# A change to a kernel

A Trainium2 kernel in raw Bass. Each change is traced through the code before it is run; then its result is given, and at the end why.

## The inputs

From the reference program:

~~~python
kernel_name = 'mk_recurrent_d2_jaxref_r8_2ba5a2'
~~~

The reference program's inputs, by name, type and shape:

~~~text
L0_attn_x: float32 [2, 1024, 128]
L0_attn_Wq: float32 [128, 128]
L0_attn_bq: float32 [128]
L0_attn_Wk: float32 [128, 128]
L0_attn_bk: float32 [128]
L0_attn_Wv: float32 [128, 128]
L0_attn_bv: float32 [128]
L0_attn_Wp: float32 [128, 128]
L0_attn_bp: float32 [128]
L0_attn_bias_table: float32 [249, 16]
L0_attn_temperature: float32 [1]
L0_ffn_router_w: float32 [8, 128]
L0_ffn_expert_bias: float32 [8]
L0_ffn_w1: float32 [8, 256, 128]
L0_ffn_w3: float32 [8, 256, 128]
L0_ffn_w2: float32 [8, 128, 256]
L0_ffn_sw1: float32 [2, 256, 128]
L0_ffn_sw3: float32 [2, 256, 128]
L0_ffn_sw2: float32 [2, 128, 256]
L1_attn_W_Q: float32 [128, 128]
L1_attn_W_K: float32 [128, 128]
L1_attn_W_V: float32 [128, 128]
L1_attn_W_O: float32 [128, 128]
L1_ffn_ln1_w: float32 [128]
L1_ffn_ln1_b: float32 [128]
L1_ffn_ln2_w: float32 [128]
L1_ffn_ln2_b: float32 [128]
L1_ffn_smha_sim: float32 [128, 8]
L1_ffn_smha_gates: float32 [8]
L1_ffn_q_proj: float32 [8, 128, 128]
L1_ffn_k_proj: float32 [8, 128, 128]
L1_ffn_v_proj: float32 [8, 128, 128]
L1_ffn_o_proj: float32 [8, 128, 128]
L1_ffn_moe_sim: float32 [128, 8]
L1_ffn_moe_gates: float32 [8]
L1_ffn_w1: float32 [8, 128, 128]
L1_ffn_w2: float32 [8, 128, 128]
~~~

## The kernel

This version passes the check below. Parts that the changes do not touch are left out, as marked.

~~~python
import math
from contextlib import ExitStack
import concourse.bass as bass
from concourse import mybir
F32 = mybir.dt.float32
BF16 = mybir.dt.bfloat16
ALU = mybir.AluOpType
ACT = mybir.ActivationFunctionType
AX = mybir.AxisListType
P = 128
C = 128
BATCH, SEQ = 2, 1024
TOK = BATCH * SEQ
NT = TOK // P
NC = TOK // 512
HEADS, HD = 16, 8
HG = 4
NG = HEADS // HG
GROUPS = BATCH * NG
KT = SEQ // P
PARTS = 3
STACK = PARTS * PARTS * HD
HID = 256
EXP = 8
FFN_SEQ = EXP + 2
REL = 249
DREV = 384
NEG = -1.0e30
LN_EPS = 1e-5
class Chain:
    def __init__(self, eng, sem):
        self.eng, self.sem, self.n, self.term = eng, sem, 0, 0
    def link(self, ins):
        self.n += 1
        ins.then_inc(self.sem, 1)
        self.eng.wait_ge(self.sem, self.term + self.n)
    def enter(self, it, per):
        self.start, self.per, self.term = self.n, per, it * per
    def leave(self, iters):
        assert self.n - self.start == self.per, (self.n - self.start, self.per)
        self.n, self.term = self.start + self.per * iters, 0
def t_steps(layer):
    if layer == 0:
        return [(h, k, 0) for h in range(2) for k in range(KT)]
    return [(h, k, max(0, k - 4 * h) * P) for h in range(2) for k in range(4 * h + 4)]
def s_units(layer):
    order = list(range(2, KT)) + [0, 1]
    return [(j, q, SEQ if layer == 0 else (q + 1) * P) for q in order for j in range(HG)]
def ring_plan(layer, carry, s_phase, t_phase):
    steps = t_steps(layer)
    n = len(steps)
    plan = [[] for _ in range(n)]
    first_of_half1 = next(i for i, s in enumerate(steps) if s[0] == 1)
    if carry:
        plan[1].append(("R", 1))
    if t_phase:
        plan[first_of_half1 + 1].append(("R", 0))
    if s_phase:
        units = s_units(layer)
        span = n - 2 if t_phase else n
        total, done, at = sum(u[2] for u in units), 0, 0
        for u in units:
            while at < span - 1 and done >= total * (at + 1) / span:
                at += 1
            plan[at].append(("S", u))
            done += u[2]
        plan[span - 1].append(("M",))
    return plan
def block_net(nc, a, out):
    ctx = ExitStack()
    with ctx:
        def sb(name, shape, dt=F32):
            return ctx.enter_context(nc.sbuf_tensor(name, shape, dt))
        def sem(name):
            return ctx.enter_context(nc.semaphore(name))
        def dram(name, shape, dt):
            return nc.dram_tensor(name, shape, dt).ap()
# ... lines 78 to 81 left out
        PS = ctx.enter_context(nc.psum_tensor("PS", [P, 8 * 512], F32))
        def bank(n, lo=0, hi=512):
            return PS[:, n * 512 + lo:n * 512 + hi]
        xT = sb("xT", [P, TOK])
# ... lines 86 to 89 left out
        sel = sb("sel", [P, P])
# ... lines 91 to 99 left out
        router = sb("router", [P, 3, EXP])
        simsq = sb("simsq", [P, 2, EXP])
        cols = sb("cols", [P, 10])
        bvb = sb("bvb", [P, C])
        erow = sb("erow", [P, 3, EXP])
        small = sb("small", [P, 10, NT])
        gl = sb("gl", [P, 3, 160])
        combT = sb("combT", [P, P])
        mx = sb("mx", [P, HG * KT])
        mres = sb("mres", [HG * KT, P])
        mrow = sb("mrow", [HG * KT, PARTS, P], BF16)
        fw = sb("fw", [P, 6 * 1024])
        arena = sb("arena", [P, 144 * 256])
        def at(kib, size):
            return arena[:, kib * 256:(kib + size) * 256]
        def bf(kib, size):
            return at(kib, size).bitcast(BF16)
        stack = {n: bf(k, 16).rearrange("p (s j t) -> p s j t", s=2, j=HG)
                 for n, k in (("Sq", 0), ("Sk", 16), ("Tq", 32), ("Tk", 48))}
        V = at(64, 8).rearrange("p (g k c) -> p g k c", g=GROUPS, k=KT)
# ... lines 120 to 122 left out
        Osb = at(96, 4).rearrange("p (s q) -> p s q", s=2)
        OT = at(100, 32).rearrange("p (g q) -> p g q", g=GROUPS)
# ... lines 125 to 153 left out
        PT = at(128, 16).rearrange("p (k q) -> p k q", k=KT)
# ... lines 155 to 172 left out
        qk_stored = [sem(f"qk_stored{l}") for l in range(2)]
        drev_ready, drev_stored = sem("drev_ready"), sem("drev_stored")
        lg_ps, gx_ready, ge_ready, comb_ready, cb_ps, cb_ev = (sem(n) for n in (
            "lg_ps", "gx_ready", "ge_ready", "comb_ready", "cb_ps", "cb_ev"))
        comb_stored = sem("comb_stored")
        sq_ready, gate_exp, gneg = sem("sq_ready"), sem("gate_exp"), sem("gneg")
        f_w = [sem(f"f_w{s}") for s in range(2)]
        f_c = [sem(f"f_c{s}") for s in range(2)]
        h_ps, a_made, g_made, y_done, y_ev = (sem(n) for n in ("h_ps", "a_made", "g_made", "y_done", "y_ev"))
        att = [{n: sem(f"{n}{l}") for n in (
            "ones_set", "s_ld0", "s_ld1", "t_ld0", "t_ld1", "h_ld0", "h_ld1", "m_ld",
            "ring_full", "ring_free", "st_ps", "e_done", "av_done", "o_ev", "m_ready", "ot_done", "v_staged", "pj_ps", "pj_ev")}
            for l in range(2)]
        rw_in, rw2_in = sem("rw_in"), sem("rw2_in")
        x_made, x_used, x_ev, vt_ps, vt_ev = (sem(n) for n in ("x_made", "x_used", "x_ev", "vt_ps", "vt_ev"))
        s1_ps, s1_max, s1_exp, s1_p, pt_ps, pt_ev, o1_ps, o1_ev = (sem(n) for n in (
            "s1_ps", "s1_max", "s1_exp", "s1_p", "pt_ps", "pt_ev", "o1_ps", "o1_ev"))
        ox_made, ox_used, hs_ev = sem("ox_made"), sem("ox_used"), sem("hs_ev")
        i_ps, i_gelu, i_g, i_used, moe_ps, moe_ev = (sem(n) for n in ("i_ps", "i_gelu", "i_g", "i_used", "moe_ps", "moe_ev"))
        fin_silu, fin_x, fin_ps, fin_ev, stored = (sem(n) for n in ("fin_silu", "fin_x", "fin_ps", "fin_ev", "stored"))
        W_LOADS = 28
        NS = [len(t_steps(l)) for l in range(2)]
        UNITS = len(s_units(0)) + 1
        def ring_base(G):
            return UNITS if isinstance(G, int) and G == 0 else (G - 1) * (UNITS + 2) + (2 * UNITS + 1)
        def ring_after_s(G):
            return UNITS if isinstance(G, int) and G == 0 else (G - 1) * (UNITS + 2) + (2 * UNITS + 1)
        def groups(eng, body, chain=None, per=0):
            body(0, 0, False, True)
            with eng.Fori(0, 3) as it:
                if chain:
                    chain.enter(it, per)
                body(it * 2 + 1, 1, True, True)
                body(it * 2 + 2, 0, True, True)
            if chain:
                chain.leave(3)
            body(GROUPS - 1, 1, True, False)
        block = ctx.enter_context(nc.Block())
        @block.sync
        def _(sp):
# ... lines 213 to 217 left out
            for l in range(2):
                for dst, src in ((wq, ("L0_attn_Wq", "L1_WQT")), (wk, ("L0_attn_Wk", "L1_WKT")), (wv, ("L0_attn_Wv", "L1_WVT"))):
                    sp.dma_start(dst[:, l, :], a[src[l]]).then_inc(w_in, 16)
                    n += 1
                w_v = a[("L0_attn_Wp", "L1_WOT")[l]].rearrange("(g j d) c -> j d g c", g=NG, j=HG)
                for j in range(HG):
                    sp.dma_start(wo[32 * j:32 * j + HD, l, :, :], w_v[j]).then_inc(w_in, 16)
                    n += 1
            for k, name in enumerate(("router_T", "L1_ffn_smha_sim", "L1_ffn_moe_sim")):
# ... lines 227 to 242 left out
            def store_qk(l):
                for which, sp32, dr, order in ((0, qsp, q_dram[l], (0, 1, 2, 0, 1)), (1, ksp, k_dram[l], (0, 1, 2))):
                    sp.wait_ge(split_done, 2 * l + which + 1)
                    for n_, part in enumerate(order):
                        for b in range(BATCH):
                            dst = dr[b * NG:(b + 1) * NG, :, n_, :, :].rearrange("g j d t -> (g j) d t")
                            sp.dma_start(dst, sp32[:, part, b * SEQ:(b + 1) * SEQ]).then_inc(qk_stored[l], 16)
            def load_stack(l, which, G, parity):
                ld = att[l][f"{which.lower()}_ld{parity}"]
                for j in range(HG):
                    for name, dr, np_, step in (("q", q_dram[l], PARTS + 2, 1), ("k", k_dram[l], PARTS, 0)):
                        src = bass.AP(tensor=dr.tensor, offset=G * (HG * np_ * HD * SEQ) + j * np_ * HD * SEQ,
                                      ap=[[step * HD * SEQ, PARTS], [SEQ, PARTS * HD], [1, SEQ]])
                        sp.dma_start(stack[which + name][0:STACK, parity, j, :], src).then_inc(ld, 16)
            def load_bias(G, parity):
                for j in range(HG):
                    src = bass.AP(tensor=drev_dram.tensor, offset=G * (HG * PARTS * DREV) + j * PARTS * DREV,
                                  ap=[[1, P], [DREV, PARTS], [1, 256]])
                    sp.dma_start(Hst[:, parity, j, :, :], src).then_inc(att[0][f"h_ld{parity}"], 16)
            def load_max(l, G, parity):
                A = att[l]
                sp.wait_ge(A["m_ready"], G + 1)
                for part in range(PARTS):
                    dst = stack["Tq"][STACK + part:STACK + part + 1, parity, :, :].rearrange("p j (q t) -> p (j q) t", t=P)
                    sp.dma_start(dst, mrow[:, part, :]).then_inc(A["m_ld"], 16)
            def attention_loads(l):
                A = att[l]
                sp.wait_ge(A["ones_set"], 1)
                sp.wait_ge(qk_stored[l], 16 * 16)
                if l == 0:
                    sp.wait_ge(drev_stored, 16 * PARTS * BATCH)
                load_stack(l, "S", 0, 0)
                if l == 0:
                    load_bias(0, 0)
                load_stack(l, "T", 0, 0)
                load_stack(l, "S", 1, 1)
                if l == 0:
                    load_bias(1, 1)
                load_stack(l, "T", 1, 1)
            def attention_feed(l):
                A = att[l]
                NSJ = NS[l] * HG
                def feed(G, parity, first, s_next, t_next):
                    load_max(l, G, parity)
                    if not first and t_next:
                        sp.wait_ge(A["st_ps"], G * NSJ)
                        if l == 0:
                            load_bias(G + 1, 1 - parity)
                    if s_next:
                        sp.wait_ge(A["ring_full"], ring_after_s(G))
                        load_stack(l, "S", G + 2, parity)
                    if not first and t_next:
                        load_stack(l, "T", G + 1, 1 - parity)
                feed(0, 0, True, True, False)
                with sp.Fori(0, 2) as it:
                    feed(it * 2 + 1, 1, False, True, True)
                    feed(it * 2 + 2, 0, False, True, True)
                feed(5, 1, False, True, True)
                feed(6, 0, False, False, True)
                feed(7, 1, False, False, False)
            store_qk(0)
            sp.wait_ge(drev_ready, 1)
            for part in range(PARTS):
                for b in range(BATCH):
                    dst = drev_dram[b * NG:(b + 1) * NG, :, part, :].rearrange("g j n -> (g j) n")
                    sp.dma_start(dst, dpart[:, part, :]).then_inc(drev_stored, 16)
            sp.wait_ge(cb_ev, 1)
            sp.dma_start(comb_dram[0], combT[:, :]).then_inc(comb_stored, 16)
            sp.wait_ge(comb_stored, 16)
            sp.wait_ge(qk_stored[0], 16 * 16)
            comb_rows = comb_dram[0].rearrange("(e t) k -> e (t k)", e=EXP)
            def load_gate(e, slot):
                sp.dma_start(cwb[:, slot, :], comb_rows[e].partition_broadcast(P)).then_inc(f_c[slot], 16)
            load_gate(0, 1)
            def next_expert(n, slot, routed):
                sp.wait_ge(y_done, n * 8 + 8)
                sp.dma_start(fw0[:, slot, 0:768], a["ffn_w"][n + 2]).then_inc(f_w[slot], 16)
                if routed:
                    load_gate(n + 1, slot)
# ... lines 322 to 327 left out
            attention_feed(0)
            sp.wait_ge(y_ev, NC)
            for n_, name in enumerate(("q_proj", "k_proj", "v_proj", "o_proj", "w1", "w2")):
                sp.dma_start(fw[:, n_ * 1024:(n_ + 1) * 1024].rearrange("p (e c) -> p e c", e=EXP),
# ... lines 332 to 337 left out
            sp.wait_ge(comb_stored, 32)
            sp.wait_ge(att[1]["pj_ev"], NC)
            rows = comb_dram[1].rearrange("(e t) k -> e (t k)", e=EXP)
            for e in range(EXP):
# ... lines 342 to 349 left out
            for c in range(NC):
                sp.wait_ge(fin_ev, c + 1)
                sp.dma_start(o_v[:, 4 * c:4 * c + 4, :], otok[:, 4 * c:4 * c + 4, :]).then_inc(stored, 16)
            sp.wait_ge(stored, 16 * NC)
        @block.gpsimd
        def _(pool):
# ... lines 356 to 375 left out
            def attention(l):
                A = att[l]
                if l == 0:
                    pool.wait_ge(split_done, 2)
                    pool.wait_ge(cb_ev, 1)
                else:
                    pool.wait_ge(cb_ev, 2)
                pool.wait_ge(v_ev, 4 * (l + 1))
                own.link(g.memset(Vst[:, :, :, :, :], 0.0))
                own.link(g.memset(Vst[:, :, :, :, HD:HD + 1], 1.0))
                g.memset(stack["Tk"][64:96, :, :, :], 1.0).then_inc(A["ones_set"], 1)
                pool.wait_ge(A["ones_set"], 1)
                def stage(G, parity, carry, s_phase):
                    if carry:
                        pool.wait_ge(A["av_done"], (G - 1) * NS[l])
                    src = V[:, G, :, :].rearrange("p k (j c) -> p k j c", j=HG)
                    g.tensor_copy(Vst[:, parity, :, :, 0:HD], src).then_inc(A["v_staged"], 1)
                groups(pool, stage)
            attention(0)
            attention(1)
        @block.scalar
        def _(act):
            s = nc.scalar
            def copies(first, dst, count_from):
                for c in range(NC):
                    act.wait_ge(tr_ps, count_from + c + 1)
                    s.activation(dst(c), bank(first + c), ACT.Copy).then_inc(tr_ev, 1)
            def split_hi(l):
                for n, (src, dst) in enumerate(((q32, qsp), (k32, ksp))):
                    act.wait_ge(q_ev if n == 0 else k_ev, 4 * (l + 1))
                    s.activation(dst[:, 0, :], src, ACT.Copy).then_inc(hi_done, 1)
                for n, (src, dst) in enumerate(((q32, qsp), (k32, ksp))):
                    act.wait_ge(rest_done, 2 * l + n + 1)
                    s.activation(dst[:, 1, :], src, ACT.Copy).then_inc(mid_done, 1)
            def gate_exps(n):
                act.wait_ge(gx_ready, n)
                s.activation(gated[:, :, :], gated[:, :, :], ACT.Exp).then_inc(ge_ready, 1)
            def attention(l):
                A = att[l]
                steps = t_steps(l)
                n_exp = len(steps) * HG
                def evac(G, half):
                    if half == 0:
                        act.wait_ge(A["av_done"], G * len(steps) + sum(1 for x in steps if x[0] == 0))
                    else:
                        act.wait_ge(A["av_done"], (G + 1) * len(steps))
                    s.activation(Osb[:, half, :], bank(7), ACT.Copy).then_inc(A["o_ev"], 1)
                def body(G, parity, carry, s_phase):
                    first_of_half1 = next(i for i, x in enumerate(steps) if x[0] == 1)
                    for i, (h, kt, off) in enumerate(steps):
                        for j in range(HG):
                            m = HG * i + j
                            act.wait_ge(A["st_ps"], G * n_exp + m + 1)
                            if i >= 2:
                                act.wait_ge(A["av_done"], G * len(steps) + i - 1)
                            elif carry:
                                act.wait_ge(A["av_done"], G * len(steps) + i - 1)
                            w = 512 - off
                            s.activation(Pr[:, m % 8, 0:w], bank(4 + m % 3, 0, w), ACT.Exp).then_inc(A["e_done"], 1)
                        if i == 0 and carry:
                            act.wait_ge(A["ring_free"], ring_base(G))
                            evac(G - 1, 1)
                        if i == first_of_half1:
                            if carry:
                                act.wait_ge(A["ring_free"], ring_base(G))
                            evac(G, 0)
                groups(act, body)
                act.wait_ge(A["ring_free"], ring_base(GROUPS - 1) + 2)
                evac(GROUPS - 1, 1)
            def root_var(n):
                act.wait_ge(var_ready, n)
                s.activation(small[:, 2, :], small[:, 1, :], ACT.Sqrt).then_inc(rstd_ready, 1)
            def root_squares(n):
                act.wait_ge(ss_ready, n)
                s.activation(gl[:, n, 128:152], gl[:, n, 128:152], ACT.Sqrt).then_inc(norm_ready, 1)
# ... lines 451 to 460 left out
            s.activation(gl[:, 0, 0:2 * EXP], erow[:, 1:3, :].rearrange("p a e -> p (a e)"), ACT.Exp, scale=-1.0).then_inc(gate_exp, 1)
            def silu_units(n_term, base):
                for u in range(8):
                    act.wait_ge(h_ps, n_term + base + u + 1)
                    if not (isinstance(n_term, int) and base + u < 2):
                        act.wait_ge(g_made, n_term + base + u - 1)
                    s.activation(fa[:, u % 2, :], bank(2 * (u % 2)), ACT.Silu).then_inc(a_made, 1)
            silu_units(0, 0)
# ... lines 469 to 473 left out
            for c in range(NC):
                s.activation(n1T[:, 512 * c:512 * (c + 1)], bank(4 + c), ACT.Silu).then_inc(y_ev, 1)
            attention(0)
            copies(4, lambda c: xtok[:, 4 * c:4 * c + 4, :].rearrange("p t c -> p (t c)"), 8)
# ... lines 478 to 492 left out
            for c in range(NC):
                act.wait_ge(att[1]["pj_ps"], c + 1)
                if c == 0:
                    act.wait_ge(att[1]["v_staged"], GROUPS)
                s.activation(sT1[:, 512 * c:512 * (c + 1)], bank(c), ACT.Copy).then_inc(att[1]["pj_ev"], 1)
            with act.Fori(0, BATCH) as b:
                act.wait_ge(x_used, b * EXP + EXP)
# ... lines 500 to 534 left out
        def _(dve):
            own = Chain(dve, dve_own)
            v = nc.vector
            mean, var, rs, dd = small[:, 0, :], small[:, 1, :], small[:, 2, :], small[:, 3, :]
            def layer_norm(n, src, dst, ready=None):
                for t in range(NT):
                    if ready and t % 4 == 0:
# ... lines 542 to 557 left out
            def split_rest(l):
                for n, (src, dst) in enumerate(((q32, qsp), (k32, ksp))):
                    dve.wait_ge(hi_done, 2 * l + n + 1)
                    v.tensor_tensor(src, src, dst[:, 0, :], ALU.subtract).then_inc(rest_done, 1)
                for n, (src, dst) in enumerate(((q32, qsp), (k32, ksp))):
                    dve.wait_ge(mid_done, 2 * l + n + 1)
                    v.tensor_tensor(dst[:, 2, :], src, dst[:, 1, :], ALU.subtract).then_inc(split_done, 1)
            def per_token(x):
                return x.unsqueeze(2).to_broadcast([P, NT, EXP])
            def per_expert(x):
                return x.unsqueeze(1).to_broadcast([P, NT, EXP])
            def gate(n):
# ... lines 570 to 593 left out
                v.tensor_tensor(comb[:, :, :].rearrange("p e t -> p t e"), gated[:, :, :], per_token(small[:, 9, :]),
                                ALU.mult).then_inc(comb_ready, 1)
                dve.wait_ge(cb_ps, n + 1)
                v.tensor_copy(combT[:, :], bank((1, 5, 5)[n], 0, P)).then_inc(cb_ev, 1)
            def gate_logits(n):
                dve.wait_ge(lg_ps, n + 1)
                v.tensor_copy(gl[:, n, 0:152], bank(4, 0, 152)).then_inc(ss_ready, 1)
                dve.wait_ge(norm_ready, n)
                own.link(v.tensor_scalar(gl[:, n, 128:152], gl[:, n, 128:152], 1e-12, None, ALU.max))
                own.link(v.reciprocal(gl[:, n, 128:152], gl[:, n, 128:152]))
                raw = gl[:, n, 0:128].rearrange("p (t e) -> p t e", e=EXP)
                own.link(v.tensor_tensor(lg[:, :, :], raw, per_token(gl[:, n, 128:144]), ALU.mult))
                own.link(v.tensor_tensor(lg[:, :, :], lg[:, :, :], per_expert(gl[:, n, 144:152]), ALU.mult))
                own.link(v.tensor_tensor(lg[:, :, :], lg[:, :, :], per_expert(erow[:, n, :]), ALU.subtract))
            def attention(l):
                A = att[l]
                def unit(U, parity, what):
                    dve.wait_ge(A["ring_full"], U + 1)
                    lo = 1024 * parity
                    if what[0] == "S":
                        j, q, w = what[1]
                        v.reduce_max(mx[:, j * KT + q:j * KT + q + 1], PS[:, lo:lo + w], axis=AX.X).then_inc(A["ring_free"], 1)
                    elif what[0] == "R":
                        G, half = what[1]
                        dst = OT[:, G, 512 * half:512 * (half + 1)]
                        v.reciprocal(dst, PS[:, lo:lo + 512]).then_inc(A["ring_free"], 1)
                        dve.wait_ge(A["ring_free"], U + 1)
                        v.tensor_tensor(dst, dst, Osb[:, half, :], ALU.mult).then_inc(A["ot_done"], 1)
                    else:
                        G = what[1]
                        n = HG * KT
                        src = PS[0:n, lo:lo + P]
                        if not (isinstance(G, int) and G == 0):
                            dve.wait_ge(A["m_ld"], G * 48)
                        own.link(v.tensor_scalar(mrow[:, 0, :], src, -1.0, None, ALU.mult))
                        v.scalar_tensor_tensor(mres[:, :], src, -1.0, mrow[:, 0, :], ALU.mult, ALU.subtract).then_inc(A["ring_free"], 1)
                        dve.wait_ge(A["ring_free"], U + 1)
                        own.link(v.tensor_copy(mrow[:, 1, :], mres[:, :]))
                        v.tensor_tensor(mrow[:, 2, :], mres[:, :], mrow[:, 1, :], ALU.subtract).then_inc(A["m_ready"], 1)
                def units(G, U, parity, plan):
                    n = 0
                    for step in plan:
                        for what in step:
                            if what[0] == "R":
                                what = ("R", (G - 1 if what[1] else G, what[1]))
                            if what[0] == "M":
                                what = ("M", G + 1)
                            unit(U + n, (parity + n) % 2, what)
                            n += 1
                def body(G, parity, carry, s_phase):
                    base = ring_base(G)
                    base_parity = ring_base(2 - parity if carry else 0) % 2
                    units(G, base, base_parity, ring_plan(l, carry, s_phase, True))
                units(-1, 0, 0, ring_plan(l, False, True, False))
                groups(dve, body, own, 4)
                last = ring_base(GROUPS - 1) + 2
                unit(last, last % 2, ("R", (GROUPS - 1, 1)))
            def x_ready(c):
                dve.wait_ge(x_in[c], 16)
            layer_norm(1, xtok, ztok, x_ready)
            dve.wait_ge(w_in, 16 * (W_LOADS + 1))
            own.link(v.tensor_scalar(qscale, temp, 0.1, 10.0, ALU.max, ALU.min))
            own.link(v.tensor_scalar(qscale, qscale, math.sqrt(C), None, ALU.mult))
            own.link(v.reciprocal(qscale, qscale))
            for c in range(NC):
                dve.wait_ge(q_ps, c + 1)
                v.tensor_scalar(q32[:, 512 * c:512 * (c + 1)], bank(4 + c), bq, qscale, ALU.add, ALU.mult).then_inc(q_ev, 1)
            def values(l, first):
                for c in range(NC):
                    dve.wait_ge(v_ps, 4 * l + c + 1)
                    b, k0 = c // 2, 4 * (c % 2)
                    dst = V[:, b * NG:(b + 1) * NG, k0:k0 + 4, :].rearrange("p g k c -> p k g c")
                    src = bank(first + c).rearrange("p (k g c) -> p k g c", k=4, g=NG)
                    if l == 0:
                        bias = bvb[:, :].rearrange("p (g c) -> p g c", g=NG).unsqueeze(1).to_broadcast([P, 4, NG, 32])
                        v.tensor_tensor(dst, src, bias, ALU.add).then_inc(v_ev, 1)
                    else:
                        v.tensor_copy(dst, src).then_inc(v_ev, 1)
            values(0, 4)
            split_rest(0)
# ... lines 674 to 688 left out
            own.link(v.reciprocal(erow[:, 1:3, :].rearrange("p a e -> p (a e)"), gl[:, 0, 0:2 * EXP]))
            v.tensor_tensor(simsq[:, :, :], router[:, 1:3, :], router[:, 1:3, :], ALU.mult).then_inc(gneg, 1)
            def ffn_units(n_term, base, slot, routed):
                for u in range(8):
                    U = base + u
# ... lines 694 to 712 left out
            for c in range(NC):
                dve.wait_ge(att[0]["pj_ps"], c + 1)
                part = slice(512 * c, 512 * (c + 1))
                dve.wait_ge(y_ev, c + 1)
                own.link(v.scalar_tensor_tensor(n1T[:, part], bank(c), bp, n1T[:, part], ALU.add, ALU.mult))
                v.tensor_tensor(xT[:, part], xT[:, part], n1T[:, part], ALU.add).then_inc(att[0]["pj_ev"], 1)
            layer_norm(2, xtok, ztok, lambda c: dve.wait_ge(tr_ev, 8 + c + 1))
            dve.wait_ge(z_ready, 8)
            layer_norm(3, ztok, zz)
            for c in range(NC):
                dve.wait_ge(q_ps, 4 + c + 1)
                v.tensor_scalar(q32[:, 512 * c:512 * (c + 1)], bank(c), 1.0 / math.sqrt(HD), None, ALU.mult).then_inc(q_ev, 1)
            values(1, 0)
            split_rest(1)
            gate_logits(1)
            gate(1)
            attention(1)
            dve.wait_ge(att[1]["pj_ev"], NC)
            dve.wait_ge(rw_in, 16 * EXP)
            with dve.Fori(0, BATCH) as b:
                own.enter(b, 16)
                tok = bass.ds(b * SEQ, SEQ)
                for e in range(EXP):
                    if e >= 2:
                        dve.wait_ge(x_used, b * EXP + e - 1)
                    v.tensor_tensor(Xe[:, e % 2, :], n1T[:, tok], rwb[:, e, tok], ALU.mult).then_inc(x_made, 1)
                dve.wait_ge(x_used, b * EXP + EXP)
                for c in range(2):
# ... lines 741 to 760 left out
                for e in range(EXP):
                    if e == 0:
                        dve.wait_ge(o1_ev, b * 2 + 2)
                    if e >= 2:
                        dve.wait_ge(ox_used, b * EXP + e - 1)
                    v.tensor_tensor(Xe[:, e % 2, :], attnT[:, tok], rwb[:, e, tok], ALU.mult).then_inc(ox_made, 1)
                dve.wait_ge(ox_used, b * EXP + EXP)
                for c in range(2):
# ... lines 769 to 775 left out
            with dve.Fori(0, BATCH) as b:
                for u in range(2 * EXP):
                    e, c = u // 2, u % 2
                    dve.wait_ge(i_gelu, b * 16 + u + 1)
                    if u >= 4:
                        dve.wait_ge(i_used, b * 16 + u - 3)
                    v.tensor_tensor(gg[:, u % 4, :], ga[:, u % 4, :], rwb[:, e, bass.ds(b * SEQ + 512 * c, 512)], ALU.mult).then_inc(i_g, 1)
                dve.wait_ge(i_used, b * 16 + 16)
                for c in range(2):
# ... lines 785 to 792 left out
        def _(pe):
            def mm(out_, lhsT, rhs, start=True, stop=True):
                return nc.tensor.matmul(out_, lhsT, rhs, start=start, stop=stop)
            def transposes(src, first, ready):
                for c in range(NC):
                    ready(c)
                    for k in range(4):
                        ins = nc.tensor.transpose(bank(first + c, P * k, P * (k + 1)), src(4 * c + k), ident[:, :])
                    ins.then_inc(tr_ps, 1)
            def project(l, w, first, done, ready):
                for c in range(NC):
                    ready(c)
                    mm(bank(first + c), w[:, l, :], xnT[:, 512 * c:512 * (c + 1)]).then_inc(done, 1)
            def project_v(l, first, ready):
                for c in range(NC):
                    ready(c)
                    for k in range(4):
                        t = 4 * c + k
                        ins = mm(bank(first + c, P * k, P * (k + 1)), xnT[:, t * P:(t + 1) * P], wv[:, l, :])
                    ins.then_inc(v_ps, 1)
            def comb_T(n, b_):
                pe.wait_ge(comb_ready, n + 1)
                nc.tensor.transpose(bank(b_, 0, P), comb[:, :, :].rearrange("p e t -> p (e t)"), ident[:, :]).then_inc(cb_ps, 1)
            def gate_products(n, srcT):
                pe.wait_ge(sq_ready, n)
                pe.wait_ge(gneg, 1)
                sq = zz.rearrange("p t c -> p (t c)")
                for t in range(NT):
                    mm(bank(4, 8 * t, 8 * t + 8), srcT[:, t * P:(t + 1) * P], router[:, n, :])
                    mm(bank(4, 128 + t, 129 + t), sq[:, t * P:(t + 1) * P], ones[:, 0:1])
                mm(bank(4, 144, 152), ones[:, :], simsq[:, n - 1, :]).then_inc(lg_ps, 1)
            def attention(l):
                A = att[l]
# ... lines 826 to 828 left out
                def s_unit(U, parity, j, q, w, slot):
                    lo = 1024 * parity
                    queries = stack["Sq"][0:STACK, slot, j, q * P:(q + 1) * P]
                    for k0 in range(0, w, 512):
                        k1 = min(w, k0 + 512)
                        extra = []
                        if l == 0 and q < 2 and k0 == 512:
                            h0 = 256 if q == 0 else 384
                            extra = [(h0, flip[:, :], Hst[:, slot, j, part, 0:512 - h0]) for part in range(PARTS)]
                        if l == 1 and k1 == w:
                            extra = [(k1 - k0 - P, identb[:, :], mask_qk[:, :])]
                        ins = mm(PS[:, lo + k0:lo + k1], queries, stack["Sk"][0:STACK, slot, j, k0:k1], stop=not extra)
                        for n, (c0, lhsT, rhs) in enumerate(extra):
                            ins = mm(PS[:, lo + k0 + c0:lo + k1], lhsT, rhs, start=False, stop=n == len(extra) - 1)
                    ins.then_inc(A["ring_full"], 1)
                def unit(U, parity, what, slot):
                    if not (isinstance(U, int) and U < 2):
                        pe.wait_ge(A["ring_free"], U - 1)
                    if what[0] == "S":
                        s_unit(U, parity, *what[1], slot)
                    elif what[0] == "R":
                        G, half = what[1]
                        pe.wait_ge(A["o_ev"], G * 2 + half + 1)
                        mm(PS[:, 1024 * parity:1024 * parity + 512], sel[:, :], Osb[:, half, :]).then_inc(A["ring_full"], 1)
                    else:
                        pe.wait_ge(A["ring_free"], U)
                        nc.tensor.transpose(PS[0:HG * KT, 1024 * parity:1024 * parity + P], mx[:, :], ident[:, :])\
                            .then_inc(A["ring_full"], 1)
                def st_step(G, i, parity, carry):
                    h, kt, off = steps[i]
                    for j in range(HG):
                        m = HG * i + j
                        if m >= 3:
                            pe.wait_ge(A["e_done"], G * n_st + m - 2)
                        elif carry:
                            pe.wait_ge(A["e_done"], G * n_st)
                        w = 512 - off
                        q0 = 512 * h + off
                        dst = bank(4 + m % 3, 0, w)
                        extra = []
                        if l == 0 and h == 0 and kt == KT - 2:
                            extra = [(0, Hst[:, parity, j, part, 0:P], flip[:, :]) for part in range(PARTS)]
                        if l == 0 and h == 0 and kt == KT - 1:
                            extra = [(q * P, Hst[:, parity, j, part, P * (1 - q):P * (2 - q)], flip[:, :])
                                     for q in range(2) for part in range(PARTS)]
                        if l == 1 and kt * P == q0:
                            extra = [(0, identb[:, :], mask_kq[:, :])]
                        ins = mm(dst, stack["Tk"][0:STACK + PARTS, parity, j, kt * P:(kt + 1) * P],
                                 stack["Tq"][0:STACK + PARTS, parity, j, q0:q0 + w], stop=not extra)
                        for n, (c0, lhsT, rhs) in enumerate(extra):
                            ins = mm(bank(4 + m % 3, c0, c0 + P), lhsT, rhs, start=False, stop=n == len(extra) - 1)
                        ins.then_inc(A["st_ps"], 1)
                def av_step(G, i, parity):
                    h, kt, off = steps[i]
                    pe.wait_ge(A["e_done"], G * n_st + HG * (i + 1))
                    if i == 0:
                        pe.wait_ge(A["v_staged"], G + 1)
                        if not (isinstance(G, int) and G == 0):
                            pe.wait_ge(A["o_ev"], G * 2)
                    if i == half0:
                        pe.wait_ge(A["o_ev"], G * 2 + 1)
                    last = i + 1 == len(steps) or steps[i + 1][0] != h
                    for j in range(HG):
                        ins = mm(PS[32 * j:32 * (j + 1), 7 * 512 + off:8 * 512], Vst[:, parity, kt, j, :],
                                 Pr[:, (HG * i + j) % 8, 0:512 - off], start=kt == 0, stop=last)
                    ins.then_inc(A["av_done"], 1)
                def body(G, parity, carry, s_phase):
                    plan = ring_plan(l, carry, s_phase, True)
                    U = 0
                    base = ring_base(G)
                    base_parity = ring_base(2 - parity if carry else 0) % 2
                    for i in range(len(steps)):
                        if i == 0:
                            wait_loads("t", G, parity)
                            pe.wait_ge(A["m_ld"], G * 48 + 48)
                            if s_phase:
                                wait_loads("s", G + 1, 1 - parity)
                                if l == 0:
                                    wait_bias(G + 1, 1 - parity)
                        st_step(G, i, parity, carry)
                        for what in plan[i]:
                            if what[0] == "R":
                                what = ("R", (G - 1 if what[1] else G, what[1]))
                            unit(base + U, (base_parity + U) % 2, what, 1 - parity)
                            U += 1
                        if i == 0 and carry:
                            av_step(G - 1, len(steps) - 1, 1 - parity)
                        if i > 0:
                            av_step(G, i - 1, parity)
                def wait_loads(which, G, parity):
                    pe.wait_ge(A[f"{which}_ld{parity}"], (G - parity) * 64 + 128)
                def wait_bias(G, parity):
                    pe.wait_ge(A[f"h_ld{parity}"], (G - parity) * 32 + 64)
                wait_loads("s", 0, 0)
                if l == 0:
                    wait_bias(0, 0)
                U = 0
                for step in ring_plan(l, False, True, False):
                    for what in step:
                        unit(U, U % 2, what, 0)
                        U += 1
                groups(pe, body)
                av_step(GROUPS - 1, len(steps) - 1, 1)
                last = ring_base(GROUPS - 1) + 2
                unit(last, last % 2, ("R", (GROUPS - 1, 1)), 0)
                pe.wait_ge(A["ot_done"], 2 * GROUPS)
                for c in range(NC):
                    for g in range(NG):
                        ins = mm(bank(c), wo[:, l, g, :], OT[:, (c // 2) * NG + g, 512 * (c % 2):512 * (c % 2 + 1)],
                                 start=g == 0, stop=g == NG - 1)
                    ins.then_inc(A["pj_ps"], 1)
            pe.wait_ge(const_done, 1)
            transposes(lambda t: xtok[:, t, :], 4, lambda c: pe.wait_ge(x_in[c], 16))
            transposes(lambda t: ztok[:, t, :], 0, lambda c: pe.wait_ge(z_ready, c + 1))
            pe.wait_ge(w_in, 16 * (W_LOADS + 1))
# ... lines 944 to 951 left out
            def up(n_term, U, u, slot, ready):
                if u == 0:
                    pe.wait_ge(f_w[slot], ready)
                if not (isinstance(n_term, int) and U < 2):
                    pe.wait_ge(g_made, n_term + U - 1)
                x = xnT[:, 512 * (u // 2):512 * (u // 2 + 1)]
                w0 = 128 * (u % 2)
                mm(bank(2 * (u % 2)), fw0[:, slot, w0:w0 + 128], x)
                mm(bank(2 * (u % 2) + 1), fw0[:, slot, 256 + w0:256 + w0 + 128], x).then_inc(h_ps, 1)
            def down(n_term, U, u, slot, first, last):
                pe.wait_ge(g_made, n_term + U + 1)
                w0 = 512 + 128 * (u % 2)
                mm(bank(4 + u // 2), fw0[:, slot, w0:w0 + 128], fg[:, u % 4, :], start=first and u % 2 == 0,
                   stop=last and u % 2 == 1).then_inc(y_done, 1)
            def expert(n_term, base, slot, ready, first=False, last=False, carry=False, flush=True):
                for u in range(8):
                    if u >= 2:
                        down(n_term, base + u - 2, u - 2, slot, first, last)
                    elif carry:
                        down(n_term, base + u - 2, 6 + u, 1 - slot, False, False)
                    up(n_term, base + u, u, slot, ready)
                if flush:
                    down(n_term, base + 6, 6, slot, first, last)
                    down(n_term, base + 7, 7, slot, first, last)
# ... lines 976 to 982 left out
            expert(0, 72, 1, 16 * 5, last=True)
            pe.wait_ge(y_ev, NC)
            attention(0)
            transposes(lambda t: xT[:, t * P:(t + 1) * P], 4, lambda c: pe.wait_ge(att[0]["pj_ev"], c + 1))
            transposes(lambda t: ztok[:, t, :], 0, lambda c: pe.wait_ge(z_ready, 4 + c + 1))
            transposes(lambda t: zz[:, t, :], 4, lambda c: pe.wait_ge(z_ready, 8 + c + 1))
# ... lines 989 to 997 left out
            pe.wait_ge(fw_in, 16 * 6)
            pe.wait_ge(att[1]["pj_ev"], NC)
            with pe.Fori(0, BATCH) as b:
                for e in range(EXP):
# ... lines 1002 to 1012 left out
                def scores(qt):
                    w = (qt + 1) * P
                    if qt >= 2:
                        pe.wait_ge(s1_p, b * KT + qt - 1)
                    lo = 1024 * (qt % 2)
                    for k0 in range(0, w, 512):
                        k1 = min(w, k0 + 512)
                        ins = mm(PS[:, lo + k0:lo + k1], qT[:, qt * P:(qt + 1) * P], kT[:, k0:k1], stop=k1 != w)
                    ins = mm(PS[:, lo + w - P:lo + w], identb[:, :], mask_qk[:, :], start=False)
                    ins.then_inc(s1_ps, 1)
                def p_transposes(qt):
                    pe.wait_ge(s1_p, b * KT + qt + 1)
                    if qt:
                        pe.wait_ge(pt_ev, b * KT + qt)
                    for k in range(qt + 1):
                        ins = nc.tensor.transpose(PS[:, 2048 + k * P:2048 + (k + 1) * P], P1[:, qt % 2, k * P:(k + 1) * P], ident[:, :])
                    ins.then_inc(pt_ps, 1)
                def values(half):
                    pe.wait_ge(pt_ev, b * KT + 4 * half + 4)
                    for kt in range(4 * half + 4):
                        off = max(0, kt - 4 * half) * P
                        ins = mm(bank(6 + half, off, 512), vtok[:, kt, :], PT[:, kt, off:512], start=kt == 0, stop=kt == 4 * half + 3)
                    ins.then_inc(o1_ps, 1)
# ... lines 1036 to 1072 left out
_NAMES = ["L0_attn_x", "L0_attn_Wq", "L0_attn_bq", "L0_attn_Wk", "L0_attn_bk", "L0_attn_Wv", "L0_attn_bv", "L0_attn_Wp",
# ... lines 1074 to 1076 left out
def kernel(**inputs):
# ... lines 1078 to 1086 left out
    def experts(w1, w3, w2):
        down = w2.transpose(0, 2, 1).reshape(w2.shape[0], 2, 128, 128).transpose(0, 2, 1, 3).reshape(w2.shape[0], 128, 256)
        return np.concatenate([w1.transpose(0, 2, 1), w3.transpose(0, 2, 1), down], axis=2)
# ... lines 1090 to 1094 left out
    for name, value in laid.items():
        value = np.ascontiguousarray(value)
        arrays["in_" + name] = value
        args[name] = nc.dram_tensor("in_" + name, value.shape, mybir.dt.from_np(value.dtype), kind="ExternalInput").ap()
    out = nc.dram_tensor("out_x", (BATCH, SEQ, C), F32, kind="ExternalOutput").ap()
# ... lines 1100 to 1103 left out
~~~

## The check

Each version is built for the chip and then run in the instruction-level simulator with its race detector on. The run must end, and the outputs must be finite and agree with the reference within bounds. A version can fail by a data race, a semaphore race, a deadlock, NaN or inf, wrong values, a read of memory that it has not written, or a refusal by the build. The simulator fills memory that was never written with NaN and refuses most reads of bytes that still belong to an earlier tile.

## Change 1, to the kernel above

~~~diff
--- before.py
+++ after.py
@@ -52,9 +52,11 @@
     plan = [[] for _ in range(n)]
     first_of_half1 = next(i for i, s in enumerate(steps) if s[0] == 1)
     if carry:
-        plan[1].append(("R", 1))
+        plan[3].append(("Q", 1))
+        plan[5].append(("R", 1))
     if t_phase:
-        plan[first_of_half1 + 1].append(("R", 0))
+        plan[first_of_half1 + 3].append(("Q", 0))
+        plan[first_of_half1 + 5].append(("R", 0))
     if s_phase:
         units = s_units(layer)
         span = n - 2 if t_phase else n
@@ -64,7 +66,7 @@
                 at += 1
             plan[at].append(("S", u))
             done += u[2]
-        plan[span - 1].append(("M",))
+        plan[span if t_phase else span - 1].append(("M",))
     return plan
 def block_net(nc, a, out):
     ctx = ExitStack()
@@ -106,6 +108,8 @@
         gl = sb("gl", [P, 3, 160])
         combT = sb("combT", [P, P])
         mx = sb("mx", [P, HG * KT])
+        sums = sb("sums", [P, 2, 16])
+        rsums = sb("rsums", [P, 2, 16])
         mres = sb("mres", [HG * KT, P])
         mrow = sb("mrow", [HG * KT, PARTS, P], BF16)
         fw = sb("fw", [P, 6 * 1024])
@@ -181,7 +185,7 @@
         h_ps, a_made, g_made, y_done, y_ev = (sem(n) for n in ("h_ps", "a_made", "g_made", "y_done", "y_ev"))
         att = [{n: sem(f"{n}{l}") for n in (
             "ones_set", "s_ld0", "s_ld1", "t_ld0", "t_ld1", "h_ld0", "h_ld1", "m_ld",
-            "ring_full", "ring_free", "st_ps", "e_done", "av_done", "o_ev", "m_ready", "ot_done", "v_staged", "pj_ps", "pj_ev")}
+            "ring_full", "ring_free", "st_ps", "e_done", "av_done", "o_ev", "m_ready", "v_staged", "rrow_zero", "sum_in", "sum_inv", "rrow_in", "pj_ps", "pj_ev")}
             for l in range(2)]
         rw_in, rw2_in = sem("rw_in"), sem("rw2_in")
         x_made, x_used, x_ev, vt_ps, vt_ev = (sem(n) for n in ("x_made", "x_used", "x_ev", "vt_ps", "vt_ev"))
@@ -282,17 +286,26 @@
             def attention_feed(l):
                 A = att[l]
                 NSJ = NS[l] * HG
+                def sums_back(G, half):
+                    sp.wait_ge(A["sum_inv"], G * 2 + (half + 1))
+                    row = OT[HD:P:32, G, 512 * half:512 * (half + 1)]
+                    sp.dma_start(row.rearrange("j (c e) -> j c e", e=16), rsums[:, half, :]).then_inc(A["rrow_in"], 16)
                 def feed(G, parity, first, s_next, t_next):
                     load_max(l, G, parity)
                     if not first and t_next:
                         sp.wait_ge(A["st_ps"], G * NSJ)
                         if l == 0:
                             load_bias(G + 1, 1 - parity)
+                    if first:
+                        sp.wait_ge(A["rrow_zero"], 1)
+                    else:
+                        sums_back(G - 1, 1)
                     if s_next:
                         sp.wait_ge(A["ring_full"], ring_after_s(G))
                         load_stack(l, "S", G + 2, parity)
                     if not first and t_next:
                         load_stack(l, "T", G + 1, 1 - parity)
+                    sums_back(G, 0)
                 feed(0, 0, True, True, False)
                 with sp.Fori(0, 2) as it:
                     feed(it * 2 + 1, 1, False, True, True)
@@ -300,6 +313,7 @@
                 feed(5, 1, False, True, True)
                 feed(6, 0, False, False, True)
                 feed(7, 1, False, False, False)
+                sums_back(GROUPS - 1, 1)
             store_qk(0)
             sp.wait_ge(drev_ready, 1)
             for part in range(PARTS):
@@ -385,12 +399,20 @@
                 own.link(g.memset(Vst[:, :, :, :, HD:HD + 1], 1.0))
                 g.memset(stack["Tk"][64:96, :, :, :], 1.0).then_inc(A["ones_set"], 1)
                 pool.wait_ge(A["ones_set"], 1)
-                def stage(G, parity, carry, s_phase):
-                    if carry:
-                        pool.wait_ge(A["av_done"], (G - 1) * NS[l])
+                def stage(G, parity):
                     src = V[:, G, :, :].rearrange("p k (j c) -> p k j c", j=HG)
                     g.tensor_copy(Vst[:, parity, :, :, 0:HD], src).then_inc(A["v_staged"], 1)
-                groups(pool, stage)
+                def body(G, parity, carry, s_phase):
+                    if s_phase:
+                        if carry:
+                            pool.wait_ge(A["av_done"], G * NS[l])
+                        stage(G + 1, 1 - parity)
+                stage(0, 0)
+                pool.wait_ge(qk_stored[l], 16 * 16)
+                if l == 0:
+                    pool.wait_ge(y_ev, NC)
+                g.memset(OT[:, :, :], 0.0).then_inc(A["rrow_zero"], 1)
+                groups(pool, body)
             attention(0)
             attention(1)
         @block.scalar
@@ -420,6 +442,8 @@
                     else:
                         act.wait_ge(A["av_done"], (G + 1) * len(steps))
                     s.activation(Osb[:, half, :], bank(7), ACT.Copy).then_inc(A["o_ev"], 1)
+                    act.wait_ge(A["o_ev"], G * 2 + (half + 1))
+                    act.dma_start(sums[:, half, :], Osb[HD:P:32, half, :].rearrange("j (c e) -> j c e", e=16)).then_inc(A["sum_in"], 16)
                 def body(G, parity, carry, s_phase):
                     first_of_half1 = next(i for i, x in enumerate(steps) if x[0] == 1)
                     for i, (h, kt, off) in enumerate(steps):
@@ -616,9 +640,7 @@
                     elif what[0] == "R":
                         G, half = what[1]
                         dst = OT[:, G, 512 * half:512 * (half + 1)]
-                        v.reciprocal(dst, PS[:, lo:lo + 512]).then_inc(A["ring_free"], 1)
-                        dve.wait_ge(A["ring_free"], U + 1)
-                        v.tensor_tensor(dst, dst, Osb[:, half, :], ALU.mult).then_inc(A["ot_done"], 1)
+                        v.tensor_tensor(dst, Osb[:, half, :], PS[:, lo:lo + 512], ALU.mult).then_inc(A["ring_free"], 1)
                     else:
                         G = what[1]
                         n = HG * KT
@@ -630,10 +652,16 @@
                         dve.wait_ge(A["ring_free"], U + 1)
                         own.link(v.tensor_copy(mrow[:, 1, :], mres[:, :]))
                         v.tensor_tensor(mrow[:, 2, :], mres[:, :], mrow[:, 1, :], ALU.subtract).then_inc(A["m_ready"], 1)
+                def invert(n, half):
+                    dve.wait_ge(A["sum_in"], n * 16 + 16)
+                    v.reciprocal(rsums[:, half, :], sums[:, half, :]).then_inc(A["sum_inv"], 1)
                 def units(G, U, parity, plan):
                     n = 0
                     for step in plan:
                         for what in step:
+                            if what[0] == "Q":
+                                invert(G * 2 - what[1], what[1])
+                                continue
                             if what[0] == "R":
                                 what = ("R", (G - 1 if what[1] else G, what[1]))
                             if what[0] == "M":
@@ -646,6 +674,7 @@
                     units(G, base, base_parity, ring_plan(l, carry, s_phase, True))
                 units(-1, 0, 0, ring_plan(l, False, True, False))
                 groups(dve, body, own, 4)
+                invert(2 * GROUPS - 1, 1)
                 last = ring_base(GROUPS - 1) + 2
                 unit(last, last % 2, ("R", (GROUPS - 1, 1)))
             def x_ready(c):
@@ -848,15 +877,15 @@
                         s_unit(U, parity, *what[1], slot)
                     elif what[0] == "R":
                         G, half = what[1]
-                        pe.wait_ge(A["o_ev"], G * 2 + half + 1)
-                        mm(PS[:, 1024 * parity:1024 * parity + 512], sel[:, :], Osb[:, half, :]).then_inc(A["ring_full"], 1)
+                        pe.wait_ge(A["rrow_in"], G * 32 + 16 * half + 16)
+                        mm(PS[:, 1024 * parity:1024 * parity + 512], sel[:, :], OT[:, G, 512 * half:512 * (half + 1)]).then_inc(A["ring_full"], 1)
                     else:
                         pe.wait_ge(A["ring_free"], U)
                         nc.tensor.transpose(PS[0:HG * KT, 1024 * parity:1024 * parity + P], mx[:, :], ident[:, :])\
                             .then_inc(A["ring_full"], 1)
-                def st_step(G, i, parity, carry):
+                def st_step(G, i, parity, carry, heads):
                     h, kt, off = steps[i]
-                    for j in range(HG):
+                    for j in heads:
                         m = HG * i + j
                         if m >= 3:
                             pe.wait_ge(A["e_done"], G * n_st + m - 2)
@@ -905,16 +934,21 @@
                                 wait_loads("s", G + 1, 1 - parity)
                                 if l == 0:
                                     wait_bias(G + 1, 1 - parity)
-                        st_step(G, i, parity, carry)
-                        for what in plan[i]:
-                            if what[0] == "R":
-                                what = ("R", (G - 1 if what[1] else G, what[1]))
-                            unit(base + U, (base_parity + U) % 2, what, 1 - parity)
-                            U += 1
-                        if i == 0 and carry:
-                            av_step(G - 1, len(steps) - 1, 1 - parity)
-                        if i > 0:
-                            av_step(G, i - 1, parity)
+                        todo = [w for w in plan[i] if w[0] != "Q"]
+                        for j in range(HG):
+                            st_step(G, i, parity, carry, (j,))
+                            if j == 1:
+                                if i == 0 and carry:
+                                    av_step(G - 1, len(steps) - 1, 1 - parity)
+                                if i > 0:
+                                    av_step(G, i - 1, parity)
+                            now = len(todo) if j == HG - 1 else 0 if j == 1 and len(todo) < 3 else 1
+                            for what in todo[:now]:
+                                if what[0] == "R":
+                                    what = ("R", (G - 1 if what[1] else G, what[1]))
+                                unit(base + U, (base_parity + U) % 2, what, 1 - parity)
+                                U += 1
+                            todo = todo[now:]
                 def wait_loads(which, G, parity):
                     pe.wait_ge(A[f"{which}_ld{parity}"], (G - parity) * 64 + 128)
                 def wait_bias(G, parity):
@@ -931,7 +965,7 @@
                 av_step(GROUPS - 1, len(steps) - 1, 1)
                 last = ring_base(GROUPS - 1) + 2
                 unit(last, last % 2, ("R", (GROUPS - 1, 1)), 0)
-                pe.wait_ge(A["ot_done"], 2 * GROUPS)
+                pe.wait_ge(A["ring_free"], last + 1)
                 for c in range(NC):
                     for g in range(NG):
                         ins = mm(bank(c), wo[:, l, g, :], OT[:, (c // 2) * NG + g, 512 * (c % 2):512 * (c % 2 + 1)],
~~~

### Trace

1. The hunks, in order.
 - `ring_plan`: adds `Q` markers at plan[3] and plan[half1+3]. R moves to plan[5] and plan[half1+5]. M moves to plan[span].
 - Buffers: `sums` and `rsums`, [128,2,16] F32.
 - Semaphores: `ot_done` goes; `rrow_zero`, `sum_in`, `sum_inv`, `rrow_in` come, per layer.
 - SP: `sums_back` DMAs `rsums` into OT rows 8, 40, 72, 104.
 - Pool: staging runs one group ahead, and OT is zeroed.
 - ACT: each `evac` also issues a DMA from Osb's sum rows to `sums`.
 - DVE: R becomes one multiply; `invert` is new; the tail gains `invert(15, 1)`.
 - PE: R's rhs becomes OT and its wait `rrow_in`. Heads, units and `av_step` interleave. The final wait is on `ring_free`.

2. Shapes and legality. `Osb[HD:P:32, half, :]` is 4 rows of 512, viewed [4,32,16], which is 2048 elements like [128,16]. The existing `store_qk` also pairs [16,8,1024] with [128,1024]. The partition step of 32 sits in dim 0 of a DMA, and the later dims stay inside the row. The new multiply takes Osb from SBUF and only one operand from PSUM. ACT may issue DMAs. The two buffers add 256 bytes per partition; the whole total cannot be formed.

3. Does R read unwritten OT rows? Pool's `g.memset(OT[:, :, :], 0.0)` increments `rrow_zero`. SP waits on it in `feed(0)`, the DMA then raises `rrow_in`, and PE waits for that. All 128 rows are written before the matmul. The definition of `sel` is left out; its old use already picked the sum rows. Values: `sel` spreads 1/sum, and DVE multiplies by Osb, as before up to rounding.

4. Does the memset hit live data? The arena aliases are partly left out. For layer 0 it waits for `qk_stored` and all of `y_ev`, after the experts. For layer 1, `cb_ev` 2 comes after the layer 0 projection that reads OT. The printed lines show no conflict.

5. Staging. `stage(0,0)` runs first and body 0 stages 1. Body G waits `av_done >= G*NS`, so group G-1, which used slot 1-parity, is finished. Body 7 has `s_phase` False, so v_staged ends at 8. PE's `G + 1` wait is matched.

6. Deadlock through SP? `feed(1)` does max(1), bias(2), then `sums_back(0,1)`, which needs DVE's Q in body 1. Body 1 on PE needs T(1) (preloaded), S(2) (from `feed(0)`), bias(2) and max(1), all issued earlier. T(2) comes after and is needed only in body 2. `sums_back(G,0)` precedes `load_max(G+1)`, while R0 (13 or 9) precedes M (14 or 10). No cycle there.

7. PE and ACT interleave. At step i, `av_step(i-1)` needs e_done 4i, and those exps need only av_step(i-3). St for m=4 needs e_done 2. `evac(G,0)` sits between the exps of half1 and half1+1, and `av_step` at half1 runs on PE one step later. This order advances. Ring parity matches: PE filters Q from the plan and DVE skips it without counting.

8. Reuse of Osb, sums and rsums. `evac(G+1,0)` waits `ring_free >= ring_base(G+1)`, which includes R(G,0), so the multiply and the DMA out of Osb half 0 are done. The same holds for half 1. `rsums` half 0 is rewritten only after R(G,0) consumed `rrow_in`.

9. `rrow_in`: can two of its DMAs be in flight? `sums_back(G,0)` waits `sum_inv` 2G+1, and that invert follows R(G-1,1) on DVE, which needed PE's `rrow_in` wait. R(G,0) separates the other pair too. Each wait is thus ordered before the next increment.

10. `sum_in`: the same question. Evac number n adds 16, and `invert(n)` waits `n * 16 + 16`. `evac(G,1)` waits `ring_base(G+1)`, which includes R(G,0), so invert(2G) is past. What orders `evac(G,0)`'s DMA after `invert(2G-1)`, at plan[3] of body G? In layer 0 half1 is 8, and PE's `av_step(G,7)` at i=8 follows R at plan[5]; ordered.

11. Layer 1: half1 is 4, so `av_step(G,3)` runs at i=4, before R at plan[5]. Units by width in tiles total 144, 14.4 per step: plan[3] receives 2 S units and plan[4] 2. If plan[3] starts at unit U0, PE issues U0+2 at i=4, j=0, which waits `ring_free >= U0+1`. DVE frees U0 only after the invert. `av_step` follows at j=1. Bodies 1 to 6 are ordered.

12. Body 7 of layer 1 has `s_phase` False, so plan holds only Q at 3, R at 5, Q at 7, R at 9. PE issues no unit at steps 0 to 4. `av_step(7,3)` brings av_done to 88 without any dependence on DVE's `invert(13, 1)`. ACT at i=4 waits `ring_base(7)` (true since body 6) and av_done 88, then issues the DMA for (7,0). DVE waits `sum_in >= 13*16+16 = 224` for the (6,1) DMA, issued by ACT at i=0.

13. Does another line order them? ACT never waits on `sum_in`; `o_ev` orders only the copies. PE's `rrow_in` wait comes at i=5, and SP's `sums_back(6,1)` blocks neither ACT nor PE before that. So the (7,0) DMA's increments, 224 to 240, are unordered with the wait at 224. The Trainium skill's DMA page warns that completion is not FIFO per issuing engine, and that two in-flight DMAs sharing one semaphore let a wait pass on the later one's increments. About sixteen exps lie between the issues, so values would normally be right, but no semaphore gives the order.

14. The tail: `evac(7,1)` waits `ring_base + 2`, after R(7,0); `invert(15)` waits 256, the final total. PE's `ring_free >= last+1` covers the last OT write.

15. Forecast: a semaphore race on layer 1's `sum_in` in the last group, where the S units that order earlier groups are absent. Dependent stale reads of `sums` would be secondary. Remaining doubt is whether the detector treats the two ACT-queue DMAs as ordered.

Verdict before the run: it fails with a semaphore race (chance of passing: 34 in 100).

### Result

The version failed with a semaphore race.

~~~text
SemaphoreRace: Activation (I-3255) increments semaphore 191:sum_in1 from 224 to 240 and is not ordered after DVE (I-5170)'s wait for it >= 224, which can be met by Activation (I-3202) (incremented it to 224) and also by this update: on hardware the wait may pass after either.
~~~

## Trying a fix

Steps 12 and 13 found it: I-3255 is the DMA of `evac(7, 0)`, I-3202 that of `evac(6, 1)`, and I-5170 the wait in `invert(13, 1)`. ACT needs `sum_inv` at `G * 2` before `evac(G, 0)`; `evac(G, 1)` already follows R(G,0) through `ring_free`.

~~~diff
--- before.py
+++ after.py
@@ -463,4 +463,5 @@
                             if carry:
                                 act.wait_ge(A["ring_free"], ring_base(G))
+                                act.wait_ge(A["sum_inv"], G * 2)
                             evac(G, 0)
                 groups(act, body)
~~~

`invert(2G-1)` raises `sum_inv` to 2G after its `sum_in` wait, so the next DMA follows that wait in every group, 14 in group 7. No deadlock appears: the invert stands at plan[3], before half1, and needs only the DMA of `evac(G - 1, 1)` from step 0 and units of earlier steps. Later `sum_inv` increments come in order from DVE. The remaining risk is a fault after layer 1's attention that the first message hid. Chance of passing: 88 in 100.

The patched version passed the check.

The run confirms that `sum_inv` at `G * 2` removes the race in this check; it was not run on a chip. The patch cures the fault. In layer 1's last group it gives up overlap: the wait stands before `evac(G, 0)`, so the copy from bank 7 into Osb waits as well. Placed inside `evac`, before `act.dma_start`, it would let the copy go first; the DMA and ACT's later instructions would still wait (not run). In the other groups ring order already held.

## Why change 1 failed

The Trainium skill's DMA page gives the deciding rule: with two DMAs in flight on one semaphore, partial increments of the later one can let a wait for the earlier one pass. A chip could then invert stale `sums`; about sixteen exps between the issues make that unlikely (not run). Before the change no DMA carried the sums and there was no `sum_in`: PE's matmul with `sel` read Osb directly after its `o_ev` wait, and DVE took the reciprocal from PSUM.

The trace in hindsight. The forecast was right. Steps 12 and 13 decided it, and both hold: the message shows the counts that they predicted, and the absence of S units in body 7, which the message does not mention, explains why nothing gave the order. Recounting step 11 confirms 144 tiles, 14.4 per step, and two S units each in plan[3] and plan[4].

Step 4 rested on arena aliases that are left out, and step 3 on the unseen definition of `sel`. The failing run settles the doubt in step 15: the detector does not take the later ACT DMA's increments as ordered after the earlier one's, nor after the DVE wait. The patched version passed, so the check found no second fault behind the first.

To carry over. When several DMAs add to one semaphore and a wait counts one of them, check that the next DMA's issue is ordered, in every loop body, either after that wait or after all the increments that the wait counts. Include the last body, where work that gave the order by chance may be absent.
